# A change to a kernel

A Trainium2 kernel in raw Bass. Each change is traced through the code before it is run; then its result is given, and at the end why.

## The inputs

The reference program's inputs, by name, type and shape:

~~~text
r_users: int32 [1024]
r_items: int32 [1024]
L0_rec_user_emb: float32 [12500, 64]
L0_rec_item_emb: float32 [25000, 64]
L0_rec_rows: int32 [375000]
L0_rec_cols: int32 [375000]
L0_rec_vals: float32 [375000]
L0_rec_phi3: float32 [12500, 64]
L0_rec_phi4: float32 [64, 1000]
L0_rec_phi2: float32 [12500, 1000]
L0_rec_user_lm_T: float32 [1000, 64]
L0_rec_item_lm: float32 [25000, 64]
~~~

## The kernel

This version passes the check below. Parts that the changes do not touch are left out, as marked.

~~~python
import numpy as np
import concourse.bass as bass
from concourse import mybir
from contextlib import ExitStack
def rec_kernel(nc, r_users, r_items, user_emb, item_emb, rows, cols, vals, phi3, phi4, phi2, user_lm_T,
               item_lm, out):
    f32, f16, i32, i16 = mybir.dt.float32, mybir.dt.float16, mybir.dt.int32, mybir.dt.int16
    ALU = mybir.AluOpType
    ACT = mybir.ActivationFunctionType
    AX = mybir.AxisListType
    P = 128
    N_USERS, DIM = user_emb.shape
    N_ITEMS = item_emb.shape[0]
    N_NODES = N_USERS + N_ITEMS
    NNZ = rows.shape[0]
    BATCH = r_users.shape[0]
    M_PHI = phi2.shape[1]
    LAYERS = 3
    BLOCKS = -(-N_NODES // P)
    BUCKETS = BLOCKS + 1
    STREAMS = 5
    FULL = NNZ // P
    TAIL = NNZ - FULL * P
    SCOLS = -(-(FULL + 1) // (2 * STREAMS)) * 2
    COLS = SCOLS * STREAMS
    SBODIES = SCOLS // 2
    HALF = 8
    LOOKS = 4
    CHUNKS = -(-((COLS * P + BUCKETS * (P - 1)) // P) // (2 * LOOKS * HALF)) * 2 * LOOKS * HALF
    LOOK_BODIES = CHUNKS // (2 * LOOKS * HALF)
    BODIES = CHUNKS // (2 * HALF)
    MAPCOLS = -(-CHUNKS // P)
    GROUPS = BATCH // P
    SLOTS = 2 * GROUPS
    KT = 8
    CREDIT = 1
    KS = M_PHI // KT
    tables = [nc.dram_tensor(f"table{l}", (P * BUCKETS, DIM), f32, kind="Internal").ap() for l in range(LAYERS)]
    sorted_dram = nc.dram_tensor("sorted_edges", (P * CHUNKS, 3), f32, kind="Internal").ap()
    map_dram = nc.dram_tensor("chunk_map", (MAPCOLS * P,), i16, kind="Internal").ap()
    first_dram = nc.dram_tensor("chunk_first_node", (MAPCOLS * P,), f16, kind="Internal").ap()
    nodes_dram = nc.dram_tensor("batch_nodes", (P * SLOTS,), f32, kind="Internal").ap()
    ctx = ExitStack()
    with ctx:
        def sb(name, shape, dt=f32):
            return ctx.enter_context(nc.sbuf_tensor(name, shape, dt))
        def pb(name, shape, dt=f32):
            return ctx.enter_context(nc.psum_tensor(name, shape, dt))
        def sem(name):
            return ctx.enter_context(nc.semaphore(name))
        acc = sb("acc", [P, BUCKETS * DIM])
        raw_rows = acc[:, 0:COLS].bitcast(i32)
        raw_cols = acc[:, COLS:2 * COLS].bitcast(i32)
        raw_vals = acc[:, 2 * COLS:3 * COLS]
# ... lines 55 to 58 left out
        srt = sb("srt", [P, CHUNKS, 3])
        phi2_g = srt[:, :, :].rearrange("p c f -> p (c f)")[:, 0:GROUPS * M_PHI].rearrange("p (g m) -> p g m", g=GROUPS)
        def carver(flat):
            at = [0]
            def carve(shape, dt=f32):
                width = int(np.prod(shape[1:]))
                words = width if dt in (f32, i32) else -(-width // 2)
                part = flat[0:shape[0], at[0]:at[0] + words]
                at[0] += words
                assert at[0] <= flat.shape[1]
                if dt != f32:
                    part = part.bitcast(dt)
                if len(shape) == 2:
                    return part
                names = "abc"[:len(shape) - 1]
                return part.rearrange(f"p ({' '.join(names)}) -> p {' '.join(names)}", **dict(zip(names, shape[1:])))
            return carve
        after_sort = carver(rec[:, :, :].rearrange("p c f -> p (c f)"))
        after_layers = carver(acc[:, :])
        iota_i = sb("iota_i", [P, BUCKETS], i32)
        iota_b = sb("iota_b", [P, BUCKETS], f16)
        iota_r = sb("iota_r", [P, P])
        tmap_i = sb("tmap_i", [P, MAPCOLS], i32)
        tmap = sb("tmap", [P, MAPCOLS])
        ident = sb("ident", [P, P])
        ident_h = sb("ident_h", [P, P], f16)
        ones = sb("ones", [P, P], f16)
        below = sb("below", [P, P], f16)
        rest = sb("rest", [P, P], f16)
        onehot = sb("onehot", [P, 2, STREAMS, BUCKETS], f16)
        picked = sb("picked", [P, BUCKETS])
        pos = sb("pos", [P, 2, STREAMS])
        pos_i = sb("pos_i", [P, 2, STREAMS], i32)
        pos_lo = sb("pos_lo", [P, 2, STREAMS], i32)
        pos_hi = sb("pos_hi", [P, 2, STREAMS], i32)
        pos_out = sb("pos_out", [P, 2, STREAMS], i32)
        rec_out = sb("rec_out", [P, 2, STREAMS, 3])
        base = sb("base", [P, STREAMS + 1, BUCKETS])
        cnt = sb("cnt", [P, BUCKETS])
        cnt_i = sb("cnt_i", [P, BUCKETS], i32)
        nch_i = sb("nch_i", [P, BUCKETS], i32)
        nch = sb("nch", [P, BUCKETS])
        ends = sb("ends", [P, BUCKETS])
        zero_b = sb("zero_b", [P, BUCKETS])
        blk = sb("blk", [P, MAPCOLS])
        blk_16 = sb("blk_16", [P, MAPCOLS], i16)
        first_16 = sb("first_16", [P, MAPCOLS], f16)
        chunk_map = sb("chunk_map_sb", [1, MAPCOLS * P], i16)
        first = sb("first", [P, CHUNKS], f16)
        low = sb("low", [P, 2, HALF])
        flags = sb("flags", [P, CHUNKS], f16)
        wanted = sb("wanted", [P, BUCKETS], f16)
        look_low = sb("look_low", [P, 2, HALF])
        look = after_sort([P, 2, HALF, P], f16)
        lookT = after_sort([P, 2, HALF, P], f16)
        row_base = sb("row_base", [P, 1])
        row_base_i = sb("row_base_i", [P, 1], i32)
        keys = after_layers([P, CHUNKS])
# ... lines 117 to 130 left out
        rounds_i = after_layers([1, 2], i32)
        tabs_g = after_layers([P, LAYERS, SLOTS, DIM])
        idx = sb("idx", [P, 2, HALF], i32)
        got = after_sort([P, 2, HALF, DIM])
        sel = after_sort([P, 2, HALF, P])
        r_i = sb("r_i", [P, 2, GROUPS], i32)
        r_f = sb("r_f", [P, 2, GROUPS])
        r_neg = sb("r_neg", [P, 2, GROUPS])
        r_c = sb("r_c", [P, 2, GROUPS])
        r_idx = sb("r_idx", [P, 2, GROUPS], i32)
# ... lines 141 to 145 left out
        n_lo = sb("n_lo", [P, 2, GROUPS], i32)
        n_hi = sb("n_hi", [P, 2, GROUPS], i32)
        t_idx = sb("t_idx", [P, 2, GROUPS], i32)
        phi3_g = sb("phi3_g", [P, GROUPS, DIM])
        ilm_g = sb("ilm_g", [P, GROUPS, DIM])
        phi4_sb = sb("phi4_sb", [DIM, M_PHI])
        ulm = sb("ulm", [KS, KT, DIM])
        phi4T = after_sort([KS, KT, DIM])
        w1 = after_sort([DIM, DIM])
        ulm9 = after_sort([KS, KT, DIM])
# ... lines 156 to 161 left out
        banks = [pb(f"bank{i}", [P, 512]) for i in range(8)]
# ... lines 163 to 166 left out
        s_lmw = sem("s_lmw")
        s_const = sem("s_const")
# ... lines 169 to 172 left out
        s_ridx = sem("s_ridx")
        s_lmg = sem("s_lmg")
# ... lines 175 to 181 left out
        s_rused = [sem(f"s_rused{h}") for h in range(2)]
# ... lines 183 to 186 left out
        s_mapo = sem("s_mapo")
        s_map = sem("s_map")
        s_srt = sem("s_srt")
        s_idx = [[sem(f"s_idx{l}{h}") for h in range(2)] for l in range(LAYERS)]
        s_got = [[sem(f"s_got{l}{h}") for h in range(2)] for l in range(LAYERS)]
        s_sel = [[sem(f"s_sel{l}{h}") for h in range(2)] for l in range(LAYERS)]
        s_prod = [[sem(f"s_prod{l}{h}") for h in range(2)] for l in range(LAYERS)]
        s_free = [[sem(f"s_free{l}{h}") for h in range(2)] for l in range(LAYERS)]
        s_nodes = sem("s_nodes")
        s_nf = sem("s_nf")
        s_mark = sem("s_mark")
# ... lines 198 to 202 left out
        s_asked = [sem(f"s_asked{h}") for h in range(2)]
        s_flag = [sem(f"s_flag{h}") for h in range(2)]
        s_low = sem("s_low")
        s_llow = sem("s_llow")
        s_fold = sem("s_fold")
        s_near = sem("s_near")
        s_nearT = sem("s_nearT")
        s_rounds = sem("s_rounds")
        s_top = sem("s_top")
# ... lines 212 to 218 left out
        s_add = sem("s_add")
        s_tab = sem("s_tab")
# ... lines 221 to 229 left out
        UR = N_USERS - U0 * P
        I0 = P - UR
        IB = (N_ITEMS - I0) // P
        IR = N_ITEMS - I0 - IB * P
        @block.sync
        def _(sp):
            sp.wait_ge(s_tail, 3)
            for raw, dram in ((raw_rows, rows), (raw_cols, cols), (raw_vals, vals)):
                sp.dma_start(raw[:, 0:FULL], dram[0:FULL * P].rearrange("(p n) -> p n", p=P)).then_inc(s_load, 16)
                sp.dma_start(raw[0:TAIL, FULL:FULL + 1], dram[FULL * P:NNZ].rearrange("(p n) -> p n", n=1)).then_inc(s_load, 16)
            sp.dma_start(r_i[:, 0, :], r_users.rearrange("(p g) -> p g", g=GROUPS)).then_inc(s_batch, 16)
            sp.dma_start(r_i[:, 1, :], r_items.rearrange("(p g) -> p g", g=GROUPS)).then_inc(s_batch, 16)
            sp.wait_ge(s_nf, 1)
            sp.dma_start(nodes_dram.rearrange("(p q) -> p q", p=P), n_f[:, :, :].rearrange("p s g -> p (s g)")).then_inc(s_nodes, 16)
            sp.dma_start(phi4_sb[:, :], phi4).then_inc(s_lmw, 16)
            sp.dma_start(ulm[:, :, :], user_lm_T.rearrange("(c k) d -> k c d", k=KS)).then_inc(s_lmw, 16)
            sp.wait_ge(s_vconst, 1)
            sp.dma_start(sorted_dram.rearrange("(p c) f -> p (c f)", p=P),
                         srt[:, :, :].rearrange("p c f -> p (c f)")).then_inc(s_zsrt, 16)
            t0 = tables[0].rearrange("(p b) d -> p b d", p=P)
            sp.dma_start(t0[:, 0:U0, :], user_emb[0:U0 * P, :].rearrange("(b p) d -> p b d", p=P)).then_inc(s_tab0, 16)
            sp.dma_start(t0[0:UR, U0, :], user_emb[U0 * P:N_USERS, :]).then_inc(s_tab0, 16)
            sp.dma_start(t0[UR:P, U0, :], item_emb[0:I0, :]).then_inc(s_tab0, 16)
            sp.dma_start(t0[:, U0 + 1:U0 + 1 + IB, :], item_emb[I0:I0 + IB * P, :].rearrange("(b p) d -> p b d", p=P)).then_inc(s_tab0, 16)
            sp.dma_start(t0[0:IR, U0 + 1 + IB, :], item_emb[I0 + IB * P:N_ITEMS, :]).then_inc(s_tab0, 16)
            zeros = srt[:, :, :].rearrange("p c f -> p (c f)")[:, 0:DIM]
            sp.dma_start(t0[IR:P, U0 + 1 + IB, :], zeros[IR:P, :]).then_inc(s_tab0, 16)
            sp.dma_start(t0[:, BLOCKS, :], zeros).then_inc(s_tab0, 16)
            sp.wait_ge(s_mapo, 1)
            sp.dma_start(map_dram.rearrange("(p j) -> p j", p=P), blk_16[:, :]).then_inc(s_map, 16)
            sp.dma_start(first_dram.rearrange("(p j) -> p j", p=P), first_16[:, :]).then_inc(s_map, 16)
            sp.wait_ge(s_map, 32)
            sp.dma_start(chunk_map[0:1, :], map_dram.rearrange("(a n) -> a n", a=1)).then_inc(s_map, 16)
            sp.dma_start(first[:, :], first_dram[0:CHUNKS].partition_broadcast(P)).then_inc(s_map, 16)
            for h in range(2):
                sp.wait_ge(s_scat[h], 16 * STREAMS * SBODIES)
            sp.wait_ge(s_tab0, 112)
            sp.dma_start(srt[:, :, :].rearrange("p c f -> p (c f)"),
                         sorted_dram.rearrange("(p c) f -> p (c f)", p=P)).then_inc(s_srt, 16)
            for l in range(LAYERS - 1):
                sp.wait_ge(s_add, CREDIT + CHUNKS * (l + 1))
                sp.dma_start(tables[l + 1].rearrange("(p b) d -> p (b d)", p=P), acc[:, :]).then_inc(s_tab, 16)
            sp.wait_ge(s_tab, 16 * (LAYERS - 1))
            sp.wait_ge(s_nodes, 16)
            sp.dma_start(nodes_in, nodes_dram.partition_broadcast(P)).then_inc(s_nodes, 16)
            sp.wait_ge(s_fin, 1)
            sp.dma_start(out.rearrange("(p g) -> p g", g=GROUPS), result[:, :]).then_inc(s_out, 16)
            sp.wait_ge(s_out, 16)
        @block.gpsimd
        def _(pool):
            pool.iota(iota_i[:, :], pattern=[[1, BUCKETS]], base=0, channel_multiplier=0).then_inc(s_const, 1)
            pool.iota(tmap_i[:, :], pattern=[[1, MAPCOLS]], base=0, channel_multiplier=MAPCOLS).then_inc(s_const, 1)
            pool.memset(ones[:, :], 1.0).then_inc(s_const, 1)
            pool.memset(ident[:, :], 0.0).then_inc(s_const, 1)
            pool.iota(row_base_i[:, :], pattern=[[0, 1]], base=0, channel_multiplier=CHUNKS).then_inc(s_const, 1)
            pool.wait_ge(s_const, 5)
            pool.affine_select(out=ident[:, :], in_=ident[:, :], compare_op=ALU.not_equal, fill=1.0,
                               base=0, pattern=[[-1, P]], channel_multiplier=1).then_inc(s_const, 1)
            pool.affine_select(out=below[:, :], in_=ones[:, :], compare_op=ALU.is_gt, fill=0.0,
                               base=0, pattern=[[1, P]], channel_multiplier=-1).then_inc(s_const, 1)
            pool.affine_select(out=rest[:, :], in_=ones[:, :], compare_op=ALU.is_ge, fill=0.0,
                               base=0, pattern=[[-1, P]], channel_multiplier=1).then_inc(s_const, 1)
            pool.wait_ge(s_ridx, 1)
            for g in range(GROUPS):
                for dst, src, side in ((phi3_g[:, g, :], phi3, 0), (ilm_g[:, g, :], item_lm, 1)):
                    pool.indirect_dma_start(dst, None, src, bass.IndirectOffsetOnAxis(r_idx[:, side, g:g + 1], 0))\
                        .then_inc(s_lmg, 16)
            pool.wait_ge(s_zsrt, 16)
            with pool.Fori(0, SBODIES) as i:
                for h in range(2):
# ... lines 300 to 306 left out
            for l in range(LAYERS - 1):
                if l:
                    pool.wait_ge(s_tab, 16 * l)
                with pool.Fori(0, BODIES) as k:
                    for h in range(2):
                        pool.wait_ge(s_idx[l][h], k + 1)
                        pool.nop(nofuse=True)
                        for j in range(HALF):
                            pool.indirect_dma_start(got[:, h, j, :], None, tables[l],
                                                    bass.IndirectOffsetOnAxis(idx[:, h, j:j + 1], 0))\
                                .then_inc(s_got[l][h], 16)
            pool.wait_ge(s_tab, 16 * (LAYERS - 1))
            for g in range(GROUPS):
                pool.indirect_dma_start(phi2_g[:, g, :], None, phi2,
                                        bass.IndirectOffsetOnAxis(r_idx[:, 0, g:g + 1], 0)).then_inc(s_lmg, 16)
            for l in range(LAYERS):
                for side in range(2):
                    for g in range(GROUPS):
                        pool.indirect_dma_start(tabs_g[:, l, side * GROUPS + g, :], None, tables[l],
                                                bass.IndirectOffsetOnAxis(t_idx[:, side, g:g + 1], 0)).then_inc(s_light, 16)
            pool.wait_ge(s_rounds, 1)
            turns = pool.value_load(rounds_i[0:1, 0:1], min_val=1, max_val=CHUNKS // 8)
            def find(r, b):
                pool.wait_ge(s_at, r + 1)
                pool.nop(nofuse=True)
                for j in range(8):
                    pool.indirect_dma_start(found[:, b, j, :], None, sorted_dram,
                                            bass.IndirectOffsetOnAxis(at_i[:, j:j + 1], 0)).then_inc(s_found, 16)
                pool.wait_ge(s_src, r + 1)
                pool.nop(nofuse=True)
                for j in range(8):
                    pool.indirect_dma_start(source[:, b, j, :], None, tables[LAYERS - 1],
                                            bass.IndirectOffsetOnAxis(src_i[:, b, j:j + 1], 0)).then_inc(s_source[b], 16)
# ... lines 340 to 343 left out
        def _(act):
            act.wait_ge(s_records, 1)
            def stage_records(i, h, first):
                if not first:
                    act.wait_ge(s_scat[h], i * (16 * STREAMS))
                act.activation(rec_out[:, h, :, :], rec_s[:, :, bass.ds(i * 2 + h, 1), :].rearrange("p s c f -> p s (c f)"), ACT.Copy)\
                   .then_inc(s_recs[h], 1)
            for h in range(2):
                stage_records(0, h, True)
            with act.Fori(1, SBODIES) as i:
                for h in range(2):
                    stage_records(i, h, False)
            act.wait_ge(s_srt, 16)
            def stage_indices(l, k, h):
                act.wait_ge(s_prod[l][h], k + 1)
                act.activation(idx[:, h, :], srt[:, bass.ds(k * (2 * HALF) + h * HALF, HALF), 2:3].rearrange("p c f -> p (c f)"), ACT.Copy)\
                   .then_inc(s_idx[l][h], 1)
            def look_ups(k, h):
                for n in range(LOOKS):
                    b = n % 2
                    turn = k * LOOKS + (h * (LOOKS // 2) + n // 2)
                    act.wait_ge(s_turned[b], turn + 2)
                    act.activation(lookT[:, b, :, :].rearrange("p j e -> p (j e)"), banks[2 + b][:, :].bitcast(f16), ACT.Copy)\
                       .then_inc(s_lookT[b], 1)
                    act.wait_ge(s_asked[b], turn + 1)
                    act.activation(flags[:, bass.ds(k * (2 * LOOKS * HALF) + (h * LOOKS + n) * HALF, HALF)],
                                   banks[4][:, b * HALF:(b + 1) * HALF], ACT.Copy).then_inc(s_flag[b], 1)
            for l in range(LAYERS - 1):
                stage_indices(l, 0, 0)
                stage_indices(l, 0, 1)
                if l == 0:
                    with act.Fori(0, LOOK_BODIES) as k:
                        for h in range(2):
                            stage_indices(l, k + 1, h)
                            look_ups(k, h)
                with act.Fori(LOOK_BODIES if l == 0 else 0, BODIES - 1) as k:
                    for h in range(2):
                        stage_indices(l, k + 1, h)
        @block.tensor
        def _(pe):
            pe.wait_ge(s_const, 8)
            for q in range(SLOTS):
                pe.wait_ge(s_mark, q + 1)
                pe.matmul(banks[5][:, 0:BUCKETS], mark_lo[:, q % 2, :], onehot[:, 0, q % 2, :], start=(q == 0), stop=(q == SLOTS - 1))\
                  .then_inc(s_marked, 1)
            def histogram(i, h, first):
                pe.wait_ge(s_hoh[h], i + 1)
                for s in range(STREAMS):
                    last = pe.matmul(count[s], ones[:, :], onehot[:, h, s, :], start=first, stop=False, skip_group_check=True)
                last.then_inc(s_hused[h], 1)
# ... lines 394 to 401 left out
            with pe.Fori(0, SBODIES) as i:
                for h in range(2):
# ... lines 404 to 407 left out
                    for s in range(STREAMS):
                        pe.wait_ge(s_read[h], i * STREAMS + s + 1)
                        last = pe.matmul(count[s], rest[:, :], onehot[:, h, s, :], start=False, stop=False, skip_group_check=True)
                    last.then_inc(s_rused[h], 1)
            def products(l, k, h):
                pe.wait_ge(s_sel[l][h], k + 1)
                pe.wait_ge(s_free[l][h], k + 1)
                pe.wait_ge(s_got[l][h], k * (16 * HALF) + 16 * HALF)
                for j in range(HALF):
                    last = pe.matmul(banks[h][:, j * DIM:(j + 1) * DIM], sel[:, h, j, :], got[:, h, j, :], start=True, stop=True)
                last.then_inc(s_prod[l][h], 1)
            def look_ups(k, h):
                def turn_over(n):
                    b = n % 2
                    turn = k * LOOKS + (h * (LOOKS // 2) + n // 2)
                    pe.wait_ge(s_look[b], turn + 1)
                    for j in range(HALF):
                        last = pe.transpose(banks[2 + b][:, :].bitcast(f16)[:, j * P:(j + 1) * P], look[:, b, j, :], ident_h[:, :])
                    last.then_inc(s_turned[b], 1)
                def ask(n):
                    b = n % 2
                    turn = k * LOOKS + (h * (LOOKS // 2) + n // 2)
                    _, at = nc.values_load_multi_w_load_instructions(
                        chunk_map[0:1, bass.ds(k * (2 * LOOKS * HALF) + (h * LOOKS + n) * HALF, HALF)],
                        engines=[mybir.EngineType.PE], min_val=0, max_val=BUCKETS - 1)
                    pe.wait_ge(s_lookT[b], turn + 1)
                    pe.wait_ge(s_flag[b], turn + 1)
                    for j in range(HALF):
                        last = pe.matmul(banks[4][:, b * HALF + j:b * HALF + j + 1], lookT[:, b, j, :], wanted[:, bass.ds(at[j], 1)], start=True, stop=True)
                    last.then_inc(s_asked[b], 1)
                turn_over(0)
                for n in range(LOOKS):
                    if n + 1 < LOOKS:
                        turn_over(n + 1)
                    ask(n)
            pe.wait_ge(s_map, 64)
            pe.wait_ge(s_wanted, 1)
            for l in range(LAYERS - 1):
                for h in range(2):
                    pe.sem_inc(s_prod[l][h], 1)
                if l == 0:
# ... lines 449 to 466 left out
            def spread(r, b):
                pe.wait_ge(s_source[b], r * (16 * 8) + 16 * 8)
                for j in range(8):
                    pe.wait_ge(s_match[j % 2], r * 8 + (b * 4 + j // 2 + 1))
                    for q in range(SLOTS):
                        last = pe.matmul(banks[6 + q // GROUPS][:, (q % GROUPS) * DIM:(q % GROUPS + 1) * DIM],
                                         match[:, j % 2, q * P:(q + 1) * P], source[:, b, j, :], start=False, stop=False, skip_group_check=True)
                    last.then_inc(s_matched[j % 2], 1)
# ... lines 475 to 501 left out
        def _(dve):
            steps = [0]
            def step(ins):
                steps[0] += 1
                ins.then_inc(s_prep, 1)
                dve.wait_ge(s_prep, steps[0])
# ... lines 508 to 515 left out
            def rstep(ins):
                n[0] += 1
                ins.then_inc(mark, 1)
                dve.wait_ge(mark, n[0])
# ... lines 520 to 531 left out
            rstep(dve.tensor_copy(n_hi_f[:, :, :], n_hi[:, :, :]))
            dve.sem_inc(s_ridx, 1)
            dve.sem_inc(s_nf, 1)
            dve.wait_ge(s_const, 8)
            step(dve.tensor_copy(iota_b[:, :], iota_i[:, :]))
            step(dve.tensor_copy(iota_r[:, :], iota_i[:, 0:P]))
            step(dve.tensor_copy(tmap[:, :], tmap_i[:, :]))
            step(dve.tensor_copy(row_base[:, :], row_base_i[:, :]))
            step(dve.tensor_copy(ident_h[:, :], ident[:, :]))
            for q in range(SLOTS):
                side, g = q // GROUPS, q % GROUPS
                if q >= 2:
                    dve.wait_ge(s_marked, q - 1)
                dve.tensor_scalar(mark_lo[:, q % 2, :], iota_b[:, 0:P], n_lo_f[:, side, g:g + 1], None, ALU.is_equal)
                dve.tensor_scalar(onehot[:, 0, q % 2, :], iota_b[:, :], n_hi_f[:, side, g:g + 1], None, ALU.is_equal).then_inc(s_mark, 1)
            dve.wait_ge(s_marked, SLOTS)
            step(dve.tensor_scalar(wanted[:, :], banks[5][:, 0:BUCKETS], 0.0, None, ALU.is_gt))
# ... lines 549 to 552 left out
            def one_hots(i, h, into):
                for s in range(STREAMS):
                    last = dve.tensor_scalar(onehot[:, h, s, :], iota_b[:, :], hi[:, bass.ds(i * 2 + (h + s * SCOLS), 1)], None, ALU.is_equal)
                last.then_inc(into[h], 1)
# ... lines 557 to 568 left out
            for h in range(2):
                dve.wait_ge(s_hused[h], SBODIES)
            step(dve.tensor_copy(base[:, 1, :], count[0]))
            for s in range(1, STREAMS):
                step(dve.tensor_tensor(base[:, s + 1, :], base[:, s, :], count[s], ALU.add))
            step(dve.tensor_scalar(cnt_i[:, :], base[:, STREAMS, :], float(P - 1), None, ALU.add))
            step(dve.tensor_scalar(nch_i[:, :], cnt_i[:, :], 7, None, ALU.arith_shift_right))
            step(dve.tensor_copy(nch[:, :], nch_i[:, :]))
            step(dve.tensor_tensor_scan(ends[:, :], nch[:, :], zero_b[:, :], 0.0, ALU.add, ALU.add))
            step(dve.tensor_tensor(cnt[:, :], ends[:, :], nch[:, :], ALU.subtract))
            step(dve.tensor_scalar(base[:, 0, :], cnt[:, :], float(P), None, ALU.mult))
            for s in range(1, STREAMS):
                step(dve.tensor_tensor(base[:, s, :], base[:, s, :], base[:, 0, :], ALU.add))
            dve.sem_inc(s_base, 1)
            for j in range(MAPCOLS):
                step(dve.tensor_scalar(picked[:, :], ends[:, :], tmap[:, j:j + 1], 0.0, ALU.is_le, ALU.add, accum_out=blk[:, j:j + 1]))
            step(dve.tensor_scalar(blk_16[:, :], blk[:, :], float(BUCKETS - 1), None, ALU.min))
            step(dve.tensor_scalar(first_16[:, :], blk[:, :], float(BUCKETS - 1), float(P), ALU.min, ALU.mult))
            dve.sem_inc(s_mapo, 1)
            pchain = [0]
            def places(i, h, first, nth):
                for s in range(STREAMS):
                    dve.wait_ge(s_rank[h], i * STREAMS + s + 1)
                    if s:
                        dve.wait_ge(s_read[h], i * STREAMS + s)
                    dve.scalar_tensor_tensor(picked[:, :], iota_b[:, :], hi[:, bass.ds(i * 2 + (h + s * SCOLS), 1)], count[s],
                                             ALU.is_equal, ALU.mult, accum_out=pos[:, h, s:s + 1]).then_inc(s_read[h], 1)
# ... lines 596 to 622 left out
            def selectors(l, k, h):
                dve.wait_ge(s_prod[l][h], k + 1)
                here = bass.ds(k * (2 * HALF) + h * HALF, HALF)
                dve.tensor_tensor(low[:, h, :], srt[:, here, 0], first[:, here], ALU.subtract).then_inc(s_low, 1)
                dve.wait_ge(s_low, k * 2 + (2 * BODIES * l + h + 1))
                for j in range(HALF):
                    c = bass.ds(k * (2 * HALF) + (h * HALF + j), 1)
                    last = dve.tensor_scalar(sel[:, h, j, :], iota_r[:, :], low[:, h, j:j + 1], srt[:, c, 1], ALU.is_equal, ALU.mult)
                last.then_inc(s_sel[l][h], 1)
            def add_products(l, k, h):
                _, at = nc.values_load_multi_w_load_instructions(
                    chunk_map[0:1, bass.ds(k * (2 * HALF) + h * HALF, HALF)], engines=[mybir.EngineType.DVE],
                    min_val=0, max_val=BUCKETS - 1)
                dve.wait_ge(s_prod[l][h], k + 2)
                for j in range(HALF):
                    dst = acc[:, bass.ds(at[j] * DIM, DIM)]
                    dve.wait_ge(s_add, k * (2 * HALF) + (l * CHUNKS + h * HALF + j + CREDIT))
                    dve.tensor_tensor(dst, dst, banks[h][:, j * DIM:(j + 1) * DIM], ALU.add).then_inc(s_add, 1)
                dve.wait_ge(s_add, k * (2 * HALF) + (l * CHUNKS + h * HALF + HALF + CREDIT))
                dve.sem_inc(s_free[l][h], 1)
            def look_ups(k, h):
                for n in range(LOOKS):
                    b = n % 2
                    turn = k * LOOKS + (h * (LOOKS // 2) + n // 2)
                    here = bass.ds(k * (2 * LOOKS * HALF) + (h * LOOKS + n) * HALF, HALF)
                    dve.wait_ge(s_turned[b], turn + 1)
                    dve.tensor_tensor(look_low[:, b, :], srt[:, here, 0], first[:, here], ALU.subtract).then_inc(s_llow, 1)
                    dve.wait_ge(s_llow, k * (2 * LOOKS) + (h * LOOKS + n + 1))
                    for j in range(HALF):
                        last = dve.tensor_scalar(look[:, b, j, :], iota_b[:, 0:P], look_low[:, b, j:j + 1], None, ALU.is_equal)
                    last.then_inc(s_look[b], 1)
            dve.wait_ge(s_srt, 16)
            dve.wait_ge(s_map, 64)
            for l in range(LAYERS - 1):
                if l:
                    dve.wait_ge(s_tab, 16 * l)
                dve.memset(acc[:, :], 0.0).then_inc(s_zacc, 1)
                for h in range(2):
                    dve.sem_inc(s_free[l][h], 1)
# ... lines 662 to 679 left out
            def nstep(ins):
                nn[0] += 1
                ins.then_inc(s_near, 1)
                dve.wait_ge(s_near, nn[0])
# ... lines 684 to 701 left out
            def pick(r, b):
                STEPS = 5
# ... lines 704 to 716 left out
            def compare(r, b):
                for j in range(8):
                    dve.wait_ge(s_matched[j % 2], r * 8 + (b * 4 + j // 2 + 1))
                    dve.tensor_scalar(match[:, j % 2, :], nodes.rearrange("p q u -> p (q u)"), found[:, b, j, 0:1], val8[:, b, j:j + 1],
                                      ALU.is_equal, ALU.mult).then_inc(s_match[j % 2], 1)
# ... lines 722 to 759 left out
_INS = ['r_users', 'r_items', 'L0_rec_user_emb', 'L0_rec_item_emb', 'L0_rec_rows', 'L0_rec_cols', 'L0_rec_vals',
        'L0_rec_phi3', 'L0_rec_phi4', 'L0_rec_phi2', 'L0_rec_user_lm_T', 'L0_rec_item_lm']
def kernel(**inputs):
# ... lines 763 to 768 left out
    for name in _INS:
        a = _np.ascontiguousarray(inputs[name])
        arrays[f"in_{name}"] = a
        args.append(nc.dram_tensor(f"in_{name}", a.shape, _mybir.dt.from_np(a.dtype), kind="ExternalInput").ap())
    batch = arrays["in_r_users"].shape[0]
    out = nc.dram_tensor("out_scores", (batch,), _mybir.dt.float32, kind="ExternalOutput").ap()
# ... lines 775 to 778 left out
~~~

## The check

Each version is built for the chip and then run in the instruction-level simulator with its race detector on. The run must end, and the outputs must be finite and agree with the reference within bounds. A version can fail by a data race, a semaphore race, a deadlock, NaN or inf, wrong values, a read of memory that it has not written, or a refusal by the build. The simulator fills memory that was never written with NaN and refuses most reads of bytes that still belong to an earlier tile.

## Change 1, to the kernel above

~~~diff
--- before.py
+++ after.py
@@ -26,7 +26,7 @@
     SBODIES = SCOLS // 2
     HALF = 8
     LOOKS = 4
-    CHUNKS = -(-((COLS * P + BUCKETS * (P - 1)) // P) // (2 * LOOKS * HALF)) * 2 * LOOKS * HALF
+    CHUNKS = -(-((COLS * P + BUCKETS * P) // P) // (2 * LOOKS * HALF)) * 2 * LOOKS * HALF
     LOOK_BODIES = CHUNKS // (2 * LOOKS * HALF)
     BODIES = CHUNKS // (2 * HALF)
     MAPCOLS = -(-CHUNKS // P)
@@ -37,7 +37,6 @@
     KS = M_PHI // KT
     tables = [nc.dram_tensor(f"table{l}", (P * BUCKETS, DIM), f32, kind="Internal").ap() for l in range(LAYERS)]
     sorted_dram = nc.dram_tensor("sorted_edges", (P * CHUNKS, 3), f32, kind="Internal").ap()
-    map_dram = nc.dram_tensor("chunk_map", (MAPCOLS * P,), i16, kind="Internal").ap()
     first_dram = nc.dram_tensor("chunk_first_node", (MAPCOLS * P,), f16, kind="Internal").ap()
     nodes_dram = nc.dram_tensor("batch_nodes", (P * SLOTS,), f32, kind="Internal").ap()
     ctx = ExitStack()
@@ -48,7 +47,7 @@
             return ctx.enter_context(nc.psum_tensor(name, shape, dt))
         def sem(name):
             return ctx.enter_context(nc.semaphore(name))
-        acc = sb("acc", [P, BUCKETS * DIM])
+        acc = sb("acc", [P, (BUCKETS + HALF - 1) * DIM])
         raw_rows = acc[:, 0:COLS].bitcast(i32)
         raw_cols = acc[:, COLS:2 * COLS].bitcast(i32)
         raw_vals = acc[:, 2 * COLS:3 * COLS]
@@ -75,42 +74,59 @@
             return carve
         after_sort = carver(rec[:, :, :].rearrange("p c f -> p (c f)"))
         after_layers = carver(acc[:, :])
+        room = sb("room", [P, 5 * P * HALF + 256])
+        for_sort = carver(room[:, :])
+        for_layers = carver(room[:, :])
+        KB = 3
+        BP = BUCKETS // KB
+        TS = 8
+        TW = CHUNKS // TS
         iota_i = sb("iota_i", [P, BUCKETS], i32)
         iota_b = sb("iota_b", [P, BUCKETS], f16)
         iota_r = sb("iota_r", [P, P])
         tmap_i = sb("tmap_i", [P, MAPCOLS], i32)
         tmap = sb("tmap", [P, MAPCOLS])
         ident = sb("ident", [P, P])
+        assert CHUNKS % 8 == 0 and BUCKETS % 3 == 0
         ident_h = sb("ident_h", [P, P], f16)
         ones = sb("ones", [P, P], f16)
         below = sb("below", [P, P], f16)
         rest = sb("rest", [P, P], f16)
-        onehot = sb("onehot", [P, 2, STREAMS, BUCKETS], f16)
-        picked = sb("picked", [P, BUCKETS])
+        onehot = for_sort([P, 2, STREAMS, BUCKETS], f16)
+        picked = for_sort([P, BUCKETS])
         pos = sb("pos", [P, 2, STREAMS])
         pos_i = sb("pos_i", [P, 2, STREAMS], i32)
         pos_lo = sb("pos_lo", [P, 2, STREAMS], i32)
         pos_hi = sb("pos_hi", [P, 2, STREAMS], i32)
         pos_out = sb("pos_out", [P, 2, STREAMS], i32)
         rec_out = sb("rec_out", [P, 2, STREAMS, 3])
-        base = sb("base", [P, STREAMS + 1, BUCKETS])
-        cnt = sb("cnt", [P, BUCKETS])
-        cnt_i = sb("cnt_i", [P, BUCKETS], i32)
-        nch_i = sb("nch_i", [P, BUCKETS], i32)
-        nch = sb("nch", [P, BUCKETS])
-        ends = sb("ends", [P, BUCKETS])
-        zero_b = sb("zero_b", [P, BUCKETS])
+        bucket_is = onehot[:, :, :, :].rearrange("p a s b -> p (a s b)")[:, 0:2 * KB * TW].rearrange("p (a c t) -> p a c t", a=2, c=KB)
+        base = for_sort([P, STREAMS + 1, BUCKETS])
+        cnt = for_sort([P, BUCKETS])
+        cnt_i = for_sort([P, BUCKETS], i32)
+        nch_i = for_sort([P, BUCKETS], i32)
+        nch = for_sort([P, BUCKETS])
+        ends = for_sort([P, BUCKETS])
+        zero_b = for_sort([P, BUCKETS])
         blk = sb("blk", [P, MAPCOLS])
-        blk_16 = sb("blk_16", [P, MAPCOLS], i16)
         first_16 = sb("first_16", [P, MAPCOLS], f16)
-        chunk_map = sb("chunk_map_sb", [1, MAPCOLS * P], i16)
+        ahead = sb("ahead", [1, CHUNKS], i16)
+        first_d = acc[:, 0:CHUNKS]
+        window = sb("window", [1, CHUNKS // HALF], i32)
         first = sb("first", [P, CHUNKS], f16)
+        zero_h = sb("zero_h", [P, P], f16)
+        zero_w = sb("zero_w", [P, HALF * DIM], f16)
+        val = sb("val", [P, 2, HALF])
+        part_node_i = sb("part_node_i", [P, KB], i32)
+        part_node = sb("part_node", [P, KB])
+        wantedT = sb("wantedT", [BP, KB, P], f16)
+        wanted_at = sb("wanted_at", [P, CHUNKS], f16)
         low = sb("low", [P, 2, HALF])
         flags = sb("flags", [P, CHUNKS], f16)
         wanted = sb("wanted", [P, BUCKETS], f16)
         look_low = sb("look_low", [P, 2, HALF])
-        look = after_sort([P, 2, HALF, P], f16)
-        lookT = after_sort([P, 2, HALF, P], f16)
+        look = for_layers([P, 2, HALF, P], f16)
+        lookT = for_layers([P, 2, HALF, P], f16)
         row_base = sb("row_base", [P, 1])
         row_base_i = sb("row_base_i", [P, 1], i32)
         keys = after_layers([P, CHUNKS])
@@ -131,8 +147,8 @@
         rounds_i = after_layers([1, 2], i32)
         tabs_g = after_layers([P, LAYERS, SLOTS, DIM])
         idx = sb("idx", [P, 2, HALF], i32)
-        got = after_sort([P, 2, HALF, DIM])
-        sel = after_sort([P, 2, HALF, P])
+        got = for_layers([P, 2, HALF, DIM])
+        sel = for_layers([P, 2, HALF, P])
         r_i = sb("r_i", [P, 2, GROUPS], i32)
         r_f = sb("r_f", [P, 2, GROUPS])
         r_neg = sb("r_neg", [P, 2, GROUPS])
@@ -146,10 +162,10 @@
         n_lo = sb("n_lo", [P, 2, GROUPS], i32)
         n_hi = sb("n_hi", [P, 2, GROUPS], i32)
         t_idx = sb("t_idx", [P, 2, GROUPS], i32)
-        phi3_g = sb("phi3_g", [P, GROUPS, DIM])
-        ilm_g = sb("ilm_g", [P, GROUPS, DIM])
-        phi4_sb = sb("phi4_sb", [DIM, M_PHI])
-        ulm = sb("ulm", [KS, KT, DIM])
+        phi3_g = after_sort([P, GROUPS, DIM])
+        ilm_g = after_sort([P, GROUPS, DIM])
+        phi4_sb = after_sort([DIM, M_PHI])
+        ulm = after_sort([KS, KT, DIM])
         phi4T = after_sort([KS, KT, DIM])
         w1 = after_sort([DIM, DIM])
         ulm9 = after_sort([KS, KT, DIM])
@@ -187,11 +203,12 @@
         s_mapo = sem("s_mapo")
         s_map = sem("s_map")
         s_srt = sem("s_srt")
-        s_idx = [[sem(f"s_idx{l}{h}") for h in range(2)] for l in range(LAYERS)]
-        s_got = [[sem(f"s_got{l}{h}") for h in range(2)] for l in range(LAYERS)]
-        s_sel = [[sem(f"s_sel{l}{h}") for h in range(2)] for l in range(LAYERS)]
-        s_prod = [[sem(f"s_prod{l}{h}") for h in range(2)] for l in range(LAYERS)]
-        s_free = [[sem(f"s_free{l}{h}") for h in range(2)] for l in range(LAYERS)]
+        s_idx = [[sem(f"s_idx{l}{h}") for h in range(2)] for l in range(LAYERS - 1)]
+        s_val = [[sem(f"s_val{l}{h}") for h in range(2)] for l in range(LAYERS - 1)]
+        s_got = [[sem(f"s_got{l}{h}") for h in range(2)] for l in range(LAYERS - 1)]
+        s_sel = [[sem(f"s_sel{l}{h}") for h in range(2)] for l in range(LAYERS - 1)]
+        s_prod = [[sem(f"s_prod{l}{h}") for h in range(2)] for l in range(LAYERS - 1)]
+        s_free = [[sem(f"s_free{l}{h}") for h in range(2)] for l in range(LAYERS - 1)]
         s_nodes = sem("s_nodes")
         s_nf = sem("s_nf")
         s_mark = sem("s_mark")
@@ -203,8 +220,15 @@
         s_asked = [sem(f"s_asked{h}") for h in range(2)]
         s_flag = [sem(f"s_flag{h}") for h in range(2)]
         s_low = sem("s_low")
+        s_windows = sem("s_windows")
+        s_expand = sem("s_expand")
+        s_expanded = sem("s_expanded")
+        s_wT = sem("s_wT")
+        s_wTc = sem("s_wTc")
+        s_wat = sem("s_wat")
         s_llow = sem("s_llow")
         s_fold = sem("s_fold")
+        s_win = sem("s_win")
         s_near = sem("s_near")
         s_nearT = sem("s_nearT")
         s_rounds = sem("s_rounds")
@@ -241,8 +265,6 @@
             sp.dma_start(r_i[:, 1, :], r_items.rearrange("(p g) -> p g", g=GROUPS)).then_inc(s_batch, 16)
             sp.wait_ge(s_nf, 1)
             sp.dma_start(nodes_dram.rearrange("(p q) -> p q", p=P), n_f[:, :, :].rearrange("p s g -> p (s g)")).then_inc(s_nodes, 16)
-            sp.dma_start(phi4_sb[:, :], phi4).then_inc(s_lmw, 16)
-            sp.dma_start(ulm[:, :, :], user_lm_T.rearrange("(c k) d -> k c d", k=KS)).then_inc(s_lmw, 16)
             sp.wait_ge(s_vconst, 1)
             sp.dma_start(sorted_dram.rearrange("(p c) f -> p (c f)", p=P),
                          srt[:, :, :].rearrange("p c f -> p (c f)")).then_inc(s_zsrt, 16)
@@ -256,10 +278,8 @@
             sp.dma_start(t0[IR:P, U0 + 1 + IB, :], zeros[IR:P, :]).then_inc(s_tab0, 16)
             sp.dma_start(t0[:, BLOCKS, :], zeros).then_inc(s_tab0, 16)
             sp.wait_ge(s_mapo, 1)
-            sp.dma_start(map_dram.rearrange("(p j) -> p j", p=P), blk_16[:, :]).then_inc(s_map, 16)
             sp.dma_start(first_dram.rearrange("(p j) -> p j", p=P), first_16[:, :]).then_inc(s_map, 16)
-            sp.wait_ge(s_map, 32)
-            sp.dma_start(chunk_map[0:1, :], map_dram.rearrange("(a n) -> a n", a=1)).then_inc(s_map, 16)
+            sp.wait_ge(s_map, 16)
             sp.dma_start(first[:, :], first_dram[0:CHUNKS].partition_broadcast(P)).then_inc(s_map, 16)
             for h in range(2):
                 sp.wait_ge(s_scat[h], 16 * STREAMS * SBODIES)
@@ -267,8 +287,10 @@
             sp.dma_start(srt[:, :, :].rearrange("p c f -> p (c f)"),
                          sorted_dram.rearrange("(p c) f -> p (c f)", p=P)).then_inc(s_srt, 16)
             for l in range(LAYERS - 1):
-                sp.wait_ge(s_add, CREDIT + CHUNKS * (l + 1))
-                sp.dma_start(tables[l + 1].rearrange("(p b) d -> p (b d)", p=P), acc[:, :]).then_inc(s_tab, 16)
+                sp.wait_ge(s_add, CREDIT + 2 * BODIES * (l + 1))
+                sp.dma_start(tables[l + 1].rearrange("(p b) d -> p (b d)", p=P), acc[:, 0:BUCKETS * DIM]).then_inc(s_tab, 16)
+            sp.dma_start(phi4_sb, phi4).then_inc(s_lmw, 16)
+            sp.dma_start(ulm, user_lm_T.rearrange("(c k) d -> k c d", k=KS)).then_inc(s_lmw, 16)
             sp.wait_ge(s_tab, 16 * (LAYERS - 1))
             sp.wait_ge(s_nodes, 16)
             sp.dma_start(nodes_in, nodes_dram.partition_broadcast(P)).then_inc(s_nodes, 16)
@@ -282,18 +304,16 @@
             pool.memset(ones[:, :], 1.0).then_inc(s_const, 1)
             pool.memset(ident[:, :], 0.0).then_inc(s_const, 1)
             pool.iota(row_base_i[:, :], pattern=[[0, 1]], base=0, channel_multiplier=CHUNKS).then_inc(s_const, 1)
-            pool.wait_ge(s_const, 5)
+            pool.iota(part_node_i[:, :], pattern=[[P * BP, KB]], base=0, channel_multiplier=P).then_inc(s_const, 1)
+            pool.memset(zero_h[:, :], 0.0).then_inc(s_const, 1)
+            pool.memset(zero_w[:, :], 0.0).then_inc(s_const, 1)
+            pool.wait_ge(s_const, 8)
             pool.affine_select(out=ident[:, :], in_=ident[:, :], compare_op=ALU.not_equal, fill=1.0,
                                base=0, pattern=[[-1, P]], channel_multiplier=1).then_inc(s_const, 1)
             pool.affine_select(out=below[:, :], in_=ones[:, :], compare_op=ALU.is_gt, fill=0.0,
                                base=0, pattern=[[1, P]], channel_multiplier=-1).then_inc(s_const, 1)
             pool.affine_select(out=rest[:, :], in_=ones[:, :], compare_op=ALU.is_ge, fill=0.0,
                                base=0, pattern=[[-1, P]], channel_multiplier=1).then_inc(s_const, 1)
-            pool.wait_ge(s_ridx, 1)
-            for g in range(GROUPS):
-                for dst, src, side in ((phi3_g[:, g, :], phi3, 0), (ilm_g[:, g, :], item_lm, 1)):
-                    pool.indirect_dma_start(dst, None, src, bass.IndirectOffsetOnAxis(r_idx[:, side, g:g + 1], 0))\
-                        .then_inc(s_lmg, 16)
             pool.wait_ge(s_zsrt, 16)
             with pool.Fori(0, SBODIES) as i:
                 for h in range(2):
@@ -315,10 +335,12 @@
                             pool.indirect_dma_start(got[:, h, j, :], None, tables[l],
                                                     bass.IndirectOffsetOnAxis(idx[:, h, j:j + 1], 0))\
                                 .then_inc(s_got[l][h], 16)
+            pool.wait_ge(s_add, CREDIT + 2 * BODIES * (LAYERS - 1))
+            for g in range(GROUPS):
+                for dst, src, side in ((phi2_g, phi2, 0), (phi3_g, phi3, 0), (ilm_g, item_lm, 1)):
+                    pool.indirect_dma_start(dst[:, g, :], None, src, bass.IndirectOffsetOnAxis(r_idx[:, side, g:g + 1], 0))\
+                        .then_inc(s_lmg, 16)
             pool.wait_ge(s_tab, 16 * (LAYERS - 1))
-            for g in range(GROUPS):
-                pool.indirect_dma_start(phi2_g[:, g, :], None, phi2,
-                                        bass.IndirectOffsetOnAxis(r_idx[:, 0, g:g + 1], 0)).then_inc(s_lmg, 16)
             for l in range(LAYERS):
                 for side in range(2):
                     for g in range(GROUPS):
@@ -356,8 +378,9 @@
             act.wait_ge(s_srt, 16)
             def stage_indices(l, k, h):
                 act.wait_ge(s_prod[l][h], k + 1)
-                act.activation(idx[:, h, :], srt[:, bass.ds(k * (2 * HALF) + h * HALF, HALF), 2:3].rearrange("p c f -> p (c f)"), ACT.Copy)\
-                   .then_inc(s_idx[l][h], 1)
+                here = bass.ds(k * (2 * HALF) + h * HALF, HALF)
+                act.activation(idx[:, h, :], srt[:, here, 2], ACT.Copy).then_inc(s_idx[l][h], 1)
+                act.activation(val[:, h, :], srt[:, here, 1], ACT.Copy).then_inc(s_val[l][h], 1)
             def look_ups(k, h):
                 for n in range(LOOKS):
                     b = n % 2
@@ -368,6 +391,11 @@
                     act.wait_ge(s_asked[b], turn + 1)
                     act.activation(flags[:, bass.ds(k * (2 * LOOKS * HALF) + (h * LOOKS + n) * HALF, HALF)],
                                    banks[4][:, b * HALF:(b + 1) * HALF], ACT.Copy).then_inc(s_flag[b], 1)
+            act.wait_ge(s_wT, 1)
+            act.activation(wantedT[:, :, :].rearrange("b c r -> b (c r)"), banks[7][0:BP, :].bitcast(f16)[:, 0:KB * P], ACT.Copy).then_inc(s_wTc, 1)
+            for n in range(TS):
+                act.wait_ge(s_expanded, n + 1)
+                act.activation(wanted_at[:, n * TW:(n + 1) * TW], banks[5 + n % 2][:, 0:TW], ACT.Copy).then_inc(s_wat, 1)
             for l in range(LAYERS - 1):
                 stage_indices(l, 0, 0)
                 stage_indices(l, 0, 1)
@@ -381,7 +409,7 @@
                         stage_indices(l, k + 1, h)
         @block.tensor
         def _(pe):
-            pe.wait_ge(s_const, 8)
+            pe.wait_ge(s_const, 11)
             for q in range(SLOTS):
                 pe.wait_ge(s_mark, q + 1)
                 pe.matmul(banks[5][:, 0:BUCKETS], mark_lo[:, q % 2, :], onehot[:, 0, q % 2, :], start=(q == 0), stop=(q == SLOTS - 1))\
@@ -409,12 +437,17 @@
                         pe.wait_ge(s_read[h], i * STREAMS + s + 1)
                         last = pe.matmul(count[s], rest[:, :], onehot[:, h, s, :], start=False, stop=False, skip_group_check=True)
                     last.then_inc(s_rused[h], 1)
+            zeros_h = zero_w[:, :]
             def products(l, k, h):
+                _, at = nc.values_load_multi_w_load_instructions(
+                    ahead[0:1, bass.ds(k * (2 * HALF) + h * HALF, HALF)],
+                    engines=[mybir.EngineType.PE], min_val=0, max_val=(HALF - 1) * DIM)
                 pe.wait_ge(s_sel[l][h], k + 1)
                 pe.wait_ge(s_free[l][h], k + 1)
                 pe.wait_ge(s_got[l][h], k * (16 * HALF) + 16 * HALF)
+                pe.matmul(banks[h][:, :], zero_h[:, :], zeros_h, start=True, stop=False, skip_group_check=True)
                 for j in range(HALF):
-                    last = pe.matmul(banks[h][:, j * DIM:(j + 1) * DIM], sel[:, h, j, :], got[:, h, j, :], start=True, stop=True)
+                    last = pe.matmul(banks[h][:, bass.ds(at[j], DIM)], sel[:, h, j, :], got[:, h, j, :], start=False, stop=(j == HALF - 1), skip_group_check=True)
                 last.then_inc(s_prod[l][h], 1)
             def look_ups(k, h):
                 def turn_over(n):
@@ -427,21 +460,30 @@
                 def ask(n):
                     b = n % 2
                     turn = k * LOOKS + (h * (LOOKS // 2) + n // 2)
-                    _, at = nc.values_load_multi_w_load_instructions(
-                        chunk_map[0:1, bass.ds(k * (2 * LOOKS * HALF) + (h * LOOKS + n) * HALF, HALF)],
-                        engines=[mybir.EngineType.PE], min_val=0, max_val=BUCKETS - 1)
                     pe.wait_ge(s_lookT[b], turn + 1)
                     pe.wait_ge(s_flag[b], turn + 1)
                     for j in range(HALF):
-                        last = pe.matmul(banks[4][:, b * HALF + j:b * HALF + j + 1], lookT[:, b, j, :], wanted[:, bass.ds(at[j], 1)], start=True, stop=True)
+                        last = pe.matmul(banks[4][:, b * HALF + j:b * HALF + j + 1], lookT[:, b, j, :], wanted_at[:, bass.ds(k * (2 * LOOKS * HALF) + ((h * LOOKS + n) * HALF + j), 1)], start=True, stop=True)
                     last.then_inc(s_asked[b], 1)
                 turn_over(0)
                 for n in range(LOOKS):
                     if n + 1 < LOOKS:
                         turn_over(n + 1)
                     ask(n)
-            pe.wait_ge(s_map, 64)
             pe.wait_ge(s_wanted, 1)
+            for c in range(KB):
+                last = pe.transpose(banks[7][0:BP, :].bitcast(f16)[:, c * P:(c + 1) * P], wanted[:, c * BP:(c + 1) * BP], ident_h[:, :])
+            last.then_inc(s_wT, 1)
+            pe.wait_ge(s_wTc, 1)
+            for n in range(TS):
+                pe.wait_ge(s_expand, n + 1)
+                if n >= 2:
+                    pe.wait_ge(s_wat, n - 1)
+                for c in range(KB):
+                    last = pe.matmul(banks[5 + n % 2][:, 0:TW], wantedT[:, c, :], bucket_is[0:BP, n % 2, c, :], start=(c == 0), stop=(c == KB - 1))
+                last.then_inc(s_expanded, 1)
+            pe.wait_ge(s_wat, TS)
+            pe.wait_ge(s_windows, 1)
             for l in range(LAYERS - 1):
                 for h in range(2):
                     pe.sem_inc(s_prod[l][h], 1)
@@ -532,11 +574,12 @@
             rstep(dve.tensor_copy(n_hi_f[:, :, :], n_hi[:, :, :]))
             dve.sem_inc(s_ridx, 1)
             dve.sem_inc(s_nf, 1)
-            dve.wait_ge(s_const, 8)
+            dve.wait_ge(s_const, 11)
             step(dve.tensor_copy(iota_b[:, :], iota_i[:, :]))
             step(dve.tensor_copy(iota_r[:, :], iota_i[:, 0:P]))
             step(dve.tensor_copy(tmap[:, :], tmap_i[:, :]))
             step(dve.tensor_copy(row_base[:, :], row_base_i[:, :]))
+            step(dve.tensor_copy(part_node[:, :], part_node_i[:, :]))
             step(dve.tensor_copy(ident_h[:, :], ident[:, :]))
             for q in range(SLOTS):
                 side, g = q // GROUPS, q % GROUPS
@@ -573,7 +616,7 @@
                 step(dve.tensor_tensor(base[:, s + 1, :], base[:, s, :], count[s], ALU.add))
             step(dve.tensor_scalar(cnt_i[:, :], base[:, STREAMS, :], float(P - 1), None, ALU.add))
             step(dve.tensor_scalar(nch_i[:, :], cnt_i[:, :], 7, None, ALU.arith_shift_right))
-            step(dve.tensor_copy(nch[:, :], nch_i[:, :]))
+            step(dve.tensor_scalar(nch[:, :], nch_i[:, :], 1.0, None, ALU.max))
             step(dve.tensor_tensor_scan(ends[:, :], nch[:, :], zero_b[:, :], 0.0, ALU.add, ALU.add))
             step(dve.tensor_tensor(cnt[:, :], ends[:, :], nch[:, :], ALU.subtract))
             step(dve.tensor_scalar(base[:, 0, :], cnt[:, :], float(P), None, ALU.mult))
@@ -582,7 +625,6 @@
             dve.sem_inc(s_base, 1)
             for j in range(MAPCOLS):
                 step(dve.tensor_scalar(picked[:, :], ends[:, :], tmap[:, j:j + 1], 0.0, ALU.is_le, ALU.add, accum_out=blk[:, j:j + 1]))
-            step(dve.tensor_scalar(blk_16[:, :], blk[:, :], float(BUCKETS - 1), None, ALU.min))
             step(dve.tensor_scalar(first_16[:, :], blk[:, :], float(BUCKETS - 1), float(P), ALU.min, ALU.mult))
             dve.sem_inc(s_mapo, 1)
             pchain = [0]
@@ -624,21 +666,18 @@
                 dve.wait_ge(s_prod[l][h], k + 1)
                 here = bass.ds(k * (2 * HALF) + h * HALF, HALF)
                 dve.tensor_tensor(low[:, h, :], srt[:, here, 0], first[:, here], ALU.subtract).then_inc(s_low, 1)
+                dve.wait_ge(s_val[l][h], k + 1)
                 dve.wait_ge(s_low, k * 2 + (2 * BODIES * l + h + 1))
                 for j in range(HALF):
-                    c = bass.ds(k * (2 * HALF) + (h * HALF + j), 1)
-                    last = dve.tensor_scalar(sel[:, h, j, :], iota_r[:, :], low[:, h, j:j + 1], srt[:, c, 1], ALU.is_equal, ALU.mult)
+                    last = dve.tensor_scalar(sel[:, h, j, :], iota_r[:, :], low[:, h, j:j + 1], val[:, h, j:j + 1], ALU.is_equal, ALU.mult)
                 last.then_inc(s_sel[l][h], 1)
             def add_products(l, k, h):
-                _, at = nc.values_load_multi_w_load_instructions(
-                    chunk_map[0:1, bass.ds(k * (2 * HALF) + h * HALF, HALF)], engines=[mybir.EngineType.DVE],
-                    min_val=0, max_val=BUCKETS - 1)
+                at = dve.value_load(window[0:1, bass.ds(k * 2 + h, 1)], min_val=0, max_val=(BUCKETS - 1) * DIM)
                 dve.wait_ge(s_prod[l][h], k + 2)
-                for j in range(HALF):
-                    dst = acc[:, bass.ds(at[j] * DIM, DIM)]
-                    dve.wait_ge(s_add, k * (2 * HALF) + (l * CHUNKS + h * HALF + j + CREDIT))
-                    dve.tensor_tensor(dst, dst, banks[h][:, j * DIM:(j + 1) * DIM], ALU.add).then_inc(s_add, 1)
-                dve.wait_ge(s_add, k * (2 * HALF) + (l * CHUNKS + h * HALF + HALF + CREDIT))
+                dve.wait_ge(s_add, k * 2 + (2 * BODIES * l + h + CREDIT))
+                dst = acc[:, bass.ds(at, HALF * DIM)]
+                dve.tensor_tensor(dst, dst, banks[h][:, :], ALU.add).then_inc(s_add, 1)
+                dve.wait_ge(s_add, k * 2 + (2 * BODIES * l + h + 1 + CREDIT))
                 dve.sem_inc(s_free[l][h], 1)
             def look_ups(k, h):
                 for n in range(LOOKS):
@@ -652,7 +691,24 @@
                         last = dve.tensor_scalar(look[:, b, j, :], iota_b[:, 0:P], look_low[:, b, j:j + 1], None, ALU.is_equal)
                     last.then_inc(s_look[b], 1)
             dve.wait_ge(s_srt, 16)
-            dve.wait_ge(s_map, 64)
+            dve.wait_ge(s_map, 32)
+            by_half = first[0:1, :].rearrange("p (n j) -> p n j", j=HALF)
+            dve.tensor_tensor(first_d[0:1, :].rearrange("p (n j) -> p n j", j=HALF), by_half,
+                              by_half[:, :, 0:1].to_broadcast([1, CHUNKS // HALF, HALF]), ALU.subtract).then_inc(s_win, 1)
+            dve.wait_ge(s_win, 1)
+            dve.tensor_scalar(ahead[:, :], first_d[0:1, :], DIM / P, None, ALU.mult).then_inc(s_win, 1)
+            dve.tensor_scalar(window[:, :], by_half[:, :, 0], DIM / P, None, ALU.mult).then_inc(s_win, 1)
+            dve.wait_ge(s_win, 3)
+            dve.sem_inc(s_windows, 1)
+            for h in range(2):
+                dve.wait_ge(s_rused[h], SBODIES)
+            for n in range(TS):
+                if n >= 2:
+                    dve.wait_ge(s_expanded, n - 1)
+                for c in range(KB):
+                    last = dve.tensor_scalar(bucket_is[0:BP, n % 2, c, :], first[0:BP, n * TW:(n + 1) * TW], part_node[0:BP, c:c + 1], None, ALU.is_equal)
+                last.then_inc(s_expand, 1)
+            dve.wait_ge(s_expanded, TS)
             for l in range(LAYERS - 1):
                 if l:
                     dve.wait_ge(s_tab, 16 * l)
~~~

### Trace

1. Hunks in order.
- `CHUNKS` is computed from `BUCKETS * P`. `map_dram`, `blk_16` and `chunk_map` go.
- `acc` gains `HALF - 1` blocks.
- `room` backs `for_sort` (onehot, picked, base, counts) and `for_layers` (look, lookT, got, sel).
- New buffers: `ahead`, `window`, `zero_h`, `zero_w`, `val`, `part_node_i`, `part_node`, `wantedT`, `wanted_at`, `first_d` over `acc`, and `bucket_is` over `onehot`.
- `phi3_g`, `ilm_g`, `phi4_sb` and `ulm` move into `rec`.
- New semaphores: s_val, s_windows, s_expand, s_expanded, s_wT, s_wTc, s_wat, s_win.
- SP: the map DMAs go, s_add thresholds change, LM loads move later. Pool: three more constants, gathers move later.
- ACT: `val`, `wantedT` and `wanted_at` copies. PE: zeroing matmul, dynamic PSUM columns, the expansion.
- DVE: `nch` has a floor of 1, `add_products` becomes one wide add, the window tables and one-hots are built.

2. Chunk bound. Does a floor of one chunk per bucket fit? Each bucket takes at most cnt/128 + 1 chunks, so the sum is at most COLS + BUCKETS, which is the new numerator. Unfilled rows come from the zeroed `sorted_dram`, so their value is 0 and their source index is 0. The bound holds.

3. Range of `ahead`. `at[j]` is (first[j] - first[0]) * DIM/P. With every bucket owning a chunk, neighbours differ by at most one bucket. Trailing chunks clip to BUCKETS-1, itself an owned bucket. HALF*DIM must equal a bank's 512 columns for `dst + banks[h]`, so DIM is 64. The largest offset is 7*64 = 448, ending at 512. A halved window start is at most (BUCKETS-1)*64, and adding 512 gives (BUCKETS+7)*64, exactly the new `acc` width. `first` in f16 holds multiples of 128; bucket numbers below 512 stay exact, since room's 5376 words over 18*BUCKETS force BUCKETS ≤ 298.

4. Carving. `for_sort`: 5 + 1 + 6 + 6 = 18 BUCKETS-wide word rows, guarded by the carver's assertion. `for_layers`: 1024 + 1024 + 1024 + 2048 = 5120 words, under 5376. BP is at most 99, a legal partition count. The net SBUF growth is small, because the room replaces those same tensors; the total cannot be formed.

5. Does the room overlay race? `bucket_is` replaces `onehot` after DVE waits `s_rused[h] >= SBODIES` for both halves, hence after PE's last one-hot reads. DVE writes `look` and `sel` only after `s_expanded >= TS`, hence after PE read `bucket_is`. ACT writes `lookT` after `s_turned`. Pool's first `got` DMA waits `s_idx`, which ACT raises after `s_prod`, which PE seeds only after `s_wat >= TS` and `s_windows`. DVE's last `picked` and `pos` writes are covered by `s_read`, on which PE waited before `s_rused`. Every crossing has an edge.

6. Expansion trips, TS = 8. n=0 and n=1: no reuse wait. n=2: DVE waits `s_expanded >= 1`, so slot 0 is read; PE waits `s_wat >= 1`, so ACT has emptied bank 5. n=7: thresholds are 6 on both, covering n=5. ACT copies each n after `s_expanded >= n+1`. Mathematically, part_node = 128*(BP*c + b), so the product picks `wanted[r, bucket(t)]`. The f16 transpose output is 128 wide per slice, so pairs are aligned as the Trainium skill's PSUM page requires. ACT's read of bank 7 waits s_wT, bank 5 and 6 reads wait s_expanded.

7. Could these waits cycle? PE blocks at `s_wTc` until ACT passes `s_srt`. `s_srt` needs scatters, ACT records, DVE places and SP's map loads, none of which needs the new PE work. PE's sort is already issued by then. `s_expand` needs `s_srt`, `s_map >= 32` and `s_rused`. SP now produces 16 + 16 on s_map, matching. No cycle.

8. Window tables. `first_d` is written under s_win 1, read after `wait_ge(s_win, 1)`; `ahead` and `window` finish at 3 before `sem_inc(s_windows, 1)`. The later `memset(acc)` follows that wait, and `raw_*` had their readers finish before the scatters. PE loads `ahead` after s_windows; DVE loads `window` after its own wait.

9. `products`. Is accumulation sound? The zero matmul has start=True over 128 partitions and 512 columns, so it clears the bank's bits and sets every column's; the eight others use start=False and add, including where at[j] repeats. The skill's PSUM page describes this rule. Zero operands are f16 and finite, set by Pool under s_const 11. Bank reuse waits `s_free`, raised after DVE's `s_add` wait.

10. `s_add` counts. Layer 0, k=0, h=0 waits CREDIT, h=1 waits CREDIT+1; middle body k=5,h=0 waits CREDIT+10; the last waits CREDIT+2*BODIES-1 and ends at CREDIT+2*BODIES, SP's threshold. Layer 1 continues from 2*BODIES. The credit's giver is in left-out lines, in unchanged form.

11. `val`. ACT writes it after `s_prod >= k+1`; PE's previous product waited `s_sel`, which follows DVE's reads of `val`. DVE waits `s_val >= k+1` first. At layer 1, PE's seed follows its last s_sel wait in program order. Ordered.

12. Moved loads. `phi2_g` writes into `srt` at `s_add` final rather than `s_tab`. ACT and DVE reads of `srt` precede those adds through s_prod, s_val and s_sel; later readers are not printed. `r_idx` is written by DVE ahead of its `s_add` increments, and Pool now waits for the last of these before the gathers, so dropping s_ridx loses nothing. `rec` is free once scatters finish, and nothing printed reads it during the layers. The LM total on s_lmg stays 3*16*GROUPS and on s_lmw 32; their waiters are left out, so a partial-count wait cannot be seen.

13. Constants: eight increments, then three selects, total 11; PE and DVE wait 11, Pool waits 8. `zero_h`, `zero_w` and `part_node_i` are covered.

14. Remaining exposure: banks 6 and 7 are used before `spread`, which accumulates with start=False; the initialising line is left out. DVE reads only one PSUM tensor per instruction, and the broadcast input is in SBUF on the same partition, so the operands are legal.

15. Forecast: no printed fault survives. The riskiest new access is the dynamic `banks[h][:, bass.ds(at[j], DIM)]` accumulation, closed by `ALU.max` in `nch`, which caps `ahead` at 448, and by the whole-bank start=True matmul. A pass is expected, with residual risk in unseen waiters and PSUM initialisation.

Verdict before the run: it passes the check (chance of passing: 77 in 100).

### Result

The version passed the check.

## Why change 1 passed

A near version failed with a data race:

~~~text
RaceCondition: Single-core race (core 0)
WRITE(room) without proper synchronization with prior op READ(room) which is PE instruction #8807, but this WRITE is only synchronized with PE instructions through #8806.
Prior Instruction I-1043 :  PE Matmult wait:S[s_read1]>=R[PE_tmp_1016] out=[dt.float32@bank0_set:[[512, 128], [1, 294]]] in=[dt.float16@room_set+1470:[[10752, 128], [1, 294]], dt.float16@rest_set:[[128, 128], [1, 128]]] start_tensor_calc=False stop_tensor_calc=False tile_size=(128, 128) tile_position=(0, 0) 
[cut]
~~~

From that version to this one:

~~~diff
--- before.py
+++ after.py
@@ -701,4 +701,6 @@
             dve.wait_ge(s_win, 3)
             dve.sem_inc(s_windows, 1)
+            for h in range(2):
+                dve.wait_ge(s_rused[h], SBODIES)
             for n in range(TS):
                 if n >= 2:
~~~

The weakest place is the reuse of `onehot`. `bucket_is` is a view of the same bytes in `room`, so when DVE builds it without a wait, it can overwrite one-hots that PE still reads in the sort's `rest` matmuls.

The near version has no wait there. Its message names a PE Matmult waiting on `s_read1`, reading `room_set+1470` over 294 columns and writing `bank0_set`. With 294 buckets, 1470 = 5 × 294 is half 1, stream 0 of `onehot`. That is likely the last trip's first `rest` matmul. The writer is cut off; it is likely the `bucket_is` `tensor_scalar`.

The earlier waits do not cover that read. `s_read` tells PE that DVE has read the count, not the reverse. `s_srt` and `s_map` come from SP's DMAs, and no printed wait makes these depend on the last `rest` matmul.

`last.then_inc(s_rused[h], 1)` follows the five matmuls, and the Trainium skill's TensorE page has matmuls complete in program order. So `dve.wait_ge(s_rused[h], SBODIES)` for both halves closes it. The rule, from the message, is that a write by one engine must be synchronized with another engine's prior read of the same bytes.

In the near version the last trip's counts have no printed later reader, so wrong values on a chip are unlikely (not run).

The trace in hindsight. Step 5 decided it: it names `s_rused[h] >= SBODIES` as the edge before `bucket_is` replaces `onehot`, the edge whose absence failed the near version. The last step ranked the `bass.ds(at[j], DIM)` accumulation as riskiest instead.

Step 4 is partly false: "the room replaces those same tensors". Only the `for_sort` group had its own `sb` space (18 × 294 = 5292 words against 5376). `look`, `lookT`, `got` and `sel` were carved by `after_sort` from `rec`.

Steps 8, 10, 12 and 14 lean on left-out lines: readers of `raw_*`, the credit, the s_lmg and s_lmw waiters, the initialisation before `spread`. The pass settles these for the simulator, along with step 4's unformed space total.

To carry over. When a new buffer is laid over one that another engine reads, check that the writer waits on a semaphore raised after that engine's last read has completed; a count that the read itself waits for, like that of `s_read` here, does not show that the read is done.
